# A change to a kernel

A Trainium2 kernel in raw Bass. Each change is traced through the code before it is run; then its result is given, and at the end why.

## The inputs

The reference program's inputs, by name, type and shape:

~~~text
L0_attn_x: float32 [2, 4096, 512]
L0_attn_time_maa_x: float32 [512]
L0_attn_time_maa: float32 [4, 1, 1, 512]
L0_attn_maa_w1: float32 [128, 512]
L0_attn_maa_w2: float32 [4, 32, 512]
L0_attn_decay_w1: float32 [64, 512]
L0_attn_decay_w2: float32 [64, 512]
L0_attn_aaa_w1: float32 [16, 512]
L0_attn_aaa_w2: float32 [16, 512]
L0_attn_kkk_w1: float32 [16, 512]
L0_attn_kkk_w2: float32 [16, 512]
L0_attn_gate_w1: float32 [128, 512]
L0_attn_gate_w2: float32 [128, 512]
L0_attn_ma_w1: float32 [16, 512]
L0_attn_ma_w2: float32 [16, 512]
L0_attn_mk_w1: float32 [16, 512]
L0_attn_mk_w2: float32 [16, 512]
L0_attn_time_decay: float32 [512]
L0_attn_time_faaaa: float32 [512]
L0_attn_time_aaaaa: float32 [512]
L0_attn_time_misc_a: float32 [512]
L0_attn_time_misc_k: float32 [512]
L0_attn_Wr: float32 [512, 512]
L0_attn_Wk: float32 [512, 512]
L0_attn_Wv: float32 [512, 512]
L0_attn_Wo: float32 [512, 512]
L0_attn_ln_w: float32 [512]
L0_attn_ln_b: float32 [512]
L0_ffn_weight_q: int8 [512, 512]
L0_ffn_weight_scale: float32 [512]
L0_ffn_bias: float32 [512]
~~~

## The kernel

This version passes the check below. Parts that the changes do not touch are left out, as marked.

~~~python
from contextlib import ExitStack
import concourse.bass as bass
from concourse import mybir
F32 = mybir.dt.float32
BF16 = mybir.dt.bfloat16
I32 = mybir.dt.int32
ALU = mybir.AluOpType
ACT = mybir.ActivationFunctionType
AX = mybir.AxisListType
P = 128
HS = 32
CHUNK = 32
HALF = CHUNK // 2
TB = 64
# ... lines 15 to 24 left out
def count(i, per_tile, k):
    return i * per_tile + k
def rwkv_ffn_kernel(nc, a, out):
    B, T, C = a["x"].shape
    KB = C // P
    QH = P // HS
# ... lines 31 to 33 left out
    TOK = B * TB
    W = KB * TOK
    NT = T // TB
    assert TOK == P and W == 512 and C % P == 0
    with ExitStack() as ctx:
# ... lines 39 to 46 left out
        w_maa2 = sb("w_maa2", [P, 4, C])
# ... lines 48 to 50 left out
        w2 = sb("w2", [P, 5, C])
        DEC, AAA, MA, KKK, MK = range(5)
        w_gate2 = sb("w_gate2", [P, C])
# ... lines 54 to 58 left out
        ident32 = sb("ident32", [P, HS])
        faaaa_T = sb("faaaa_T", [P, KB, HS])
# ... lines 61 to 75 left out
        mix = sb("mix", [P, KB, B, TB])
        lo = sb("lo", [P, TOK])
        XWA, XK, XV, XRG = range(4)
        xm = [sb(f"xm_{n}", [P, KB, B, TB]) for n in ("wa", "k", "v", "rg")]
        hid = [sb(f"hid_{n}", [P, TOK]) for n in ("wa", "k", "g")]
# ... lines 81 to 90 left out
        r_raw = sb("r_raw", [P, G, CHUNK])
        val = sb("val", [P, W])
        aq = sb("aq", [P, G, 2, CHUNK])
        bt, kt = sb("bt", [P, G, CHUNK]), sb("kt", [P, G, CHUNK])
        spare = w_ffn_int[:].rearrange("p k n two -> p (k n two)").bitcast(F32)
        spare_used = [0]
        def in_spare(groups):
            lo_, hi_ = spare_used[0], spare_used[0] + groups * HS
            assert hi_ <= KB * C * 2
            spare_used[0] = hi_
            return spare[:, lo_:hi_].rearrange("p (g t) -> p g t", t=HS)
        plast = sb("plast", [P, G])
        vT = sb("vT", [P, G, HS])
        bl, kl = in_spare(G), in_spare(G)
        vT_raw = in_spare(G)
        v_sum = sb("v_sum", [P, G])
        qk = in_spare(G)
        qkT = sb("qkT", [P, G, HS])
        rk = sb("rk", [P, G])
        pm = sb("pm", [P, G, 3, CHUNK])
        km = sb("km", [P, G, 3, CHUNK])
        mt = sb("mt", [P, G, CHUNK])
        pt = in_spare(G)
        pw = sb("pw", [P, G, 3, HALF])
        px = pm[:, :, 0, :]
        tx = sb("tx", [P, G, CHUNK])
        te = in_spare(G)
        rhs_sb = sb("rhs_sb", [P, GS, HS])
        u_sb = sb("u_sb", [P, GS, HS])
        state = [sb(f"state{n}", [P, GS, HS]) for n in range(2)]
        s_old = in_spare(GS)
        s_new = in_spare(GS)
        gate = sb("gate", [P, W])
        rkv = sb("rkv", [P, W])
        xres = sb("xres", [P, C])
        y_sb, yc, ysq = sb("y_sb", [P, W]), sb("yc", [P, W]), sb("ysq", [P, W])
        gn_var = sb("gn_var", [P, G])
        gn_rstd = sb("gn_rstd", [P, W])
        bn2, mv2, rs2 = sb("bn2", [P, 6]), sb("mv2", [P, 2]), sb("rs2", [P, 2])
        x2n = sb("x2n", [P, C])
        qs = sb("qs", [P, 3])
        q_bf = sb("q_bf", [P, C], BF16)
        qT = sb("qT", [P, KB, TOK], BF16)
        x2b = sb("x2b", [P, C])
# ... lines 135 to 141 stand in the diff
                             "pool_const", "const_done", "masks_done", "ffn_done"))
        pe_turns = sem("pe_turns")
        (p_xT, p_lo, p_xm, p_hid, p_hg, p_z, p_a, p_ma, p_mk, p_k, p_kkk, p_v, p_r) = (
            sem(f"p_{n}") for n in "xT lo xm hid hg z a ma mk k kkk v r".split())
        (v_st1, v_xn, v_xx, v_mix, v_xm, v_sigc, v_w, v_cum, v_kk, v_sqT, v_kss, v_ss, v_rn, v_kkn, v_a, v_b, v_k1,
         v_wm, v_k, v_q) = (
            sem(f"v_{n}") for n in
            "st1 xn xx mix xm sigc w cum kk sqT kss ss rn kkn a b k1 wm k q".split())
        (a_carry, a_xT, a_lo, a_hid, a_hg, a_z, a_sig, a_a, a_ma, a_mk, a_k, a_sq, a_lnsig, a_p, a_pinv,
         a_lnss, a_rn, a_ew, a_v, a_r) = (
            sem(f"a_{n}") for n in
            "carry xT lo hid hg z sig a ma mk k sq lnsig p pinv lnss rn ew v r".split())
        g_rs1, g_xm, g_k2, g_k3, g_k4, g_b0 = (sem(f"g_{n}") for n in "rs1 xm k2 k3 k4 b0".split())
        (p_sb, p_sk, p_p1, p_p2, p_p3, p_t3, p_t, p_rhs, p_u, p_s, p_g) = (
            sem(f"p_{n}") for n in "sb sk p1 p2 p3 t3 t rhs u s g".split())
        (v_pl, v_vraw, v_vsum, v_vT, v_qkT, v_rk, v_blT, v_klT, v_pm, v_mt, v_km, v_e, v_px, v_p1T, v_te1, v_t1,
         v_p2T, v_t2, v_p3T, v_te, v_t3, v_tx, v_teT, v_t, v_rhs, v_snew, v_state, v_rkv) = (
            sem(f"v_{n}") for n in
            ("pl vraw vsum vT qkT rk blT klT pm mt km e px p1T te1 t1 "
             "p2T t2 p3T te t3 tx teT t rhs snew state rkv").split())
        a_p1, a_p2, a_p3, a_u, a_y, a_g = (sem(f"a_{n}") for n in "p1 p2 p3 u y g".split())
        g_bl, g_kl, g_qk, g_qkf, g_rkv, g_pt, g_ps, g_t0, g_sold = (
            sem(f"g_{n}") for n in "bl kl qk qkf rkv pt ps t0 sold".split())
        p_o, p_qT, p_ffn = (sem(f"p_{n}") for n in "o qT ffn".split())
        (v_ysqT, v_yvar, v_yrs, v_z1, v_z2, v_yg, v_x2, v_st2, v_x2n, v_qs, v_q1, v_q2, v_ffn) = (
            sem(f"v_{n}") for n in "ysqT yvar yrs z1 z2 yg x2 st2 x2n qs q1 q2 ffn".split())
        a_ysq, a_lnv, a_rstd, a_qT = (sem(f"a_{n}") for n in "ysq lnv rstd qT".split())
        g_z3, g_rs2, g_x2b, g_out = (sem(f"g_{n}") for n in "z3 rs2 x2b out".split())
        x_tiles = a["x"].rearrange("b (n t) c -> n b t c", t=TB)
        out_tiles = out.rearrange("b (n t) c -> n b t c", t=TB)
        def rows(name):
            return a[name].rearrange("(k p) n -> p k n", p=P)
        R1 = a["decay_w1"].shape[1]
        R2 = a["aaa_w1"].shape[1]
        RG = a["maa_w2"].shape[1]
        LIN = 64
        assert R1 <= LIN and LIN + 2 * R2 <= ONE_ROW
        mix_loads = [(maa_x[:], a["time_maa_x"]), (maa[:], a["time_maa"]), (w_maa1[:], rows("maa_w1"))]
        mix_padded_loads = [(w_maa2[RG * g:RG * (g + 1), g, :], a["maa_w2"][g]) for g in range(4)] + [
            (w_hwa[:, :, 0:R1], rows("decay_w1")),
            (w_hwa[:, :, LIN:LIN + R2], rows("aaa_w1")),
            (w_hwa[:, :, LIN + R2:LIN + 2 * R2], rows("ma_w1")),
            (w_hk[:, :, 0:R2], rows("kkk_w1")),
            (w_hk[:, :, LIN:LIN + R2], rows("mk_w1")),
        ]
        project_loads = [
            (w_k[:], rows("Wk")),
            (w2[0:R1, DEC, :], a["decay_w2"]),
            (w2[LIN:LIN + R2, AAA, :], a["aaa_w2"]),
            (w2[LIN + R2:LIN + 2 * R2, MA, :], a["ma_w2"]),
            (w2[0:R2, KKK, :], a["kkk_w2"]),
            (w2[LIN:LIN + R2, MK, :], a["mk_w2"]),
            (w2[ONE_ROW:ONE_ROW + 1, DEC, :], a["time_decay"]),
            (w2[ONE_ROW:ONE_ROW + 1, AAA, :], a["time_aaaaa"]),
            (w2[ONE_ROW:ONE_ROW + 1, MA, :], a["time_misc_a"]),
            (w2[ONE_ROW:ONE_ROW + 1, MK, :], a["time_misc_k"]),
            (w_r[:], rows("Wr")), (w_v[:], rows("Wv")), (w_gate1[:], rows("gate_w1")),
        ]
        other_loads = [
            (w_gate2[:], a["gate_w2"]),
# ... lines 202 to 214 left out
        def quad(h):
            return slice(HS * h, HS * h + HS)
        def half(h):
            return slice(GH * h, GH * h + GH)
        def step_half(h):
            return slice(SH * h, SH * h + SH)
# ... lines 221 to 229 left out
        def solutions(bank):
            return bank[:, U_AT:].rearrange("p (g t) -> p g t", t=HS)
# ... lines 232 to 276 left out
        def _(pool):
# ... lines 278 to 285 left out
            def constants():
                pool.memset(w_maa2[:], 0.0).then_inc(zeroed, 1)
                pool.memset(w_hwa[:], 0.0).then_inc(zeroed, 1)
                pool.memset(w_hk[:], 0.0).then_inc(zeroed, 1)
                pool.memset(w2[:], 0.0).then_inc(zeroed, 1)
# ... lines 291 to 329 left out
            def mixed_inputs(i, first, last):
                for n in range(first, last + 1):
                    pool.wait_ge(v_xm, count(i, 4, n + 1))
                    add(xm[n][:], xm[n][:], xT[:, :, :, 1:]).then_inc(g_xm, 1)
            def key_gate(i):
# ... lines 335 to 337 left out
                pool.wait_ge(a_k, count(i, 1, 1))
# ... lines 339 to 363 left out
            def weighted_bonus(m):
                pool.wait_ge(v_qkT, count(m, 1, 1))
                by_block = qkT[:].rearrange("p (k n) t -> p k n t", k=KB)
                mul(by_block, by_block, faaaa_T[:].unsqueeze(2).to_broadcast([P, KB, B * NC, HS])).then_inc(g_qkf, 1)
            def bonus_values(m):
                pool.wait_ge(v_rk, count(m, 1, 1))
                mul(qkT[:], vT_raw, rk[:].unsqueeze(2).to_broadcast([P, G, HS])).then_inc(g_rkv, 1)
            def decayed_state(m, c, h):
                pool.wait_ge(v_state, count(m, STEPS, step(c, h)))
                s = step_half(h)
                pl = plast[:].rearrange("p (g c) -> p g c", c=NC)[:, s, c:c + 1].to_broadcast([P, SH, HS])
# ... lines 375 to 387 left out
            def tile_step(i, mix=True, project=True, solve=True, finish=True):
# ... lines 389 to 408 left out
                if mix:
                    mixed_inputs(j, XWA, XK)
                if finish:
                    norm2_rstd(n)
                if mix:
                    mixed_inputs(j, XV, XV)
# ... lines 415 to 419 left out
                if mix:
                    mixed_inputs(j, XRG, XRG)
# ... lines 422 to 437 left out
        def _(act):
            def run(out_, in_, func, **kw):
                return nc.scalar.activation(out_, in_, func, **kw)
            def front_transposed(i):
                act.wait_ge(g_xm, count(i, 4, 0))
                act.wait_ge(v_mix, count(i, 1, 0))
                run(xT[:, :, :, 0:1], xT[:, :, :, TB:TB + 1], ACT.Copy).then_inc(a_carry, 1)
                act.wait_ge(a_carry, count(i, 1, 1))
                act.wait_ge(p_xT, count(i, 1, 1))
                run(xT[:, :, :, 1:], fb[0][:].rearrange("p (k b t) -> p k b t", k=KB, b=B),
                    ACT.Copy).then_inc(a_xT, 1)
            def low_rank(i):
                act.wait_ge(p_lo, count(i, 1, 1))
                run(lo[:], fb[1][:, 0:TOK], ACT.Tanh).then_inc(a_lo, 1)
            def hidden(i, n):
                act.wait_ge(p_hid, count(i, 2, n + 1))
                bank = fb[n]
                run(hid[n][0:LIN, :], bank[0:LIN, 0:TOK], ACT.Tanh)
                run(hid[n][LIN:, :], bank[LIN:, 0:TOK], ACT.Identity, bias=one_row[LIN:, :]).then_inc(a_hid, 1)
            def gate_hidden(i):
                act.wait_ge(p_hg, count(i, 1, 1))
                run(hid[2][:], fb[1][:, 0:TOK], ACT.Tanh).then_inc(a_hg, 1)
            def keys(i):
                act.wait_ge(p_k, count(i, 1, 1))
                act.wait_ge(g_k4, count(i, 1, 0))
                run(kraw[:], fb[0][:], ACT.Copy).then_inc(a_k, 1)
            def decay_gate(i):
                act.wait_ge(p_z, count(i, 1, 1))
                run(z[:], fb[2][:], ACT.Copy).then_inc(a_z, 1)
                run(sig[:], fb[2][:], ACT.Sigmoid).then_inc(a_sig, 1)
            def squares(i):
                act.wait_ge(v_kk, count(i, 1, 1))
                act.wait_ge(v_sqT, count(i, 1, 0))
                run(sq[:], kk[:], ACT.Square).then_inc(a_sq, 1)
            def a_gate(i):
                act.wait_ge(p_a, count(i, 1, 1))
                act.wait_ge(v_b, count(i, 1, 0))
                run(ga[:], fb[0][:], ACT.Sigmoid).then_inc(a_a, 1)
            def ma_gate(i):
                act.wait_ge(p_ma, count(i, 1, 1))
                run(gma[:], fb[1][:], ACT.Sigmoid).then_inc(a_ma, 1)
            def mk_gate(i):
                act.wait_ge(p_mk, count(i, 1, 1))
                run(gmk[:], fb[0][:], ACT.Sigmoid).then_inc(a_mk, 1)
            def log_sigmoid(i):
                act.wait_ge(v_sigc, count(i, 1, 1))
                run(lnsig[:], lnsig[:], ACT.Ln).then_inc(a_lnsig, 1)
            def log_squares(i):
                act.wait_ge(v_ss, count(i, 1, 1))
                run(kss[:], kss[:], ACT.Ln, scale=SS_SCALE).then_inc(a_lnss, 1)
            def exponentials(i):
                act.wait_ge(a_lnss, count(i, 1, 1))
                run(kss[:], kss[:], ACT.Exp, scale=-0.5, bias=ss_shift[:]).then_inc(a_rn, 1)
                act.wait_ge(v_cum, count(i, 1, 1))
                run(pinv[:], cum[:], ACT.Exp, scale=-DECAY_SCALE).then_inc(a_pinv, 1)
                cum_c = cum[:].rearrange("p (g t) -> p g t", t=CHUNK)
                act.wait_ge(v_pl, count(i, 1, 0))
                run(pdec[:, :, 1:], cum_c, ACT.Exp, scale=DECAY_SCALE).then_inc(a_p, 1)
            def key_decay(i):
                act.wait_ge(v_wm, count(i, 1, 1))
                run(z[:], z[:], ACT.Exp).then_inc(a_ew, 1)
            def queries(i):
                act.wait_ge(p_r, count(i, 1, 1))
                act.wait_ge(v_q, count(i, 1, 0))
                run(r_raw[:], fb[1][:].rearrange("p (g t) -> p g t", t=CHUNK), ACT.Copy).then_inc(a_r, 1)
            def values(i):
                act.wait_ge(p_v, count(i, 1, 1))
                act.wait_ge(v_vraw, count(i, 1, 0))
                run(val[:], fb[2][:], ACT.Copy).then_inc(a_v, 1)
            def power(m, h, ready, done):
                act.wait_ge(ready, count(m, 2, h + 1))
                run(pw[:, half(h), 0, :], stacked(rb[h], 3)[:, :, 0, :], ACT.Copy).then_inc(done, 1)
            def power1(m, h):
                act.wait_ge(p_p1, count(m, 2, h + 1))
                act.wait_ge(g_t0, count(m, 2, h + 1))
                run(pw[:, half(h), 0, :], stacked(rb[h], 2)[:, :, 0, :], ACT.Copy).then_inc(a_p1, 1)
            def solution(m, c, h):
                act.wait_ge(p_u, count(m, STEPS, step(c, h)))
                run(u_sb[:, step_half(h)], solutions(step_bank(c, h)), ACT.Copy).then_inc(a_u, 1)
            def outputs(m, c, h):
                act.wait_ge(v_snew, count(m, STEPS, step(c, h)))
                act.wait_ge(v_z1, count(m, 1, 0))
                run(y_sb[:].rearrange("p (g c t) -> p g c t", c=NC, t=CHUNK)[:, step_half(h), c, :],
                    step_part(step_bank(c, h), OUT), ACT.Copy).then_inc(a_y, 1)
# ... lines 522 to 528 stand in the diff
                run(ysq[:], y_sb[:], ACT.Square).then_inc(a_ysq, 1)
            def log_variance(n):
                act.wait_ge(v_yvar, count(n, 1, 1))
                run(gn_var[:], gn_var[:], ACT.Ln, scale=1.0 / HS, bias=gn_eps[:]).then_inc(a_lnv, 1)
            def inverse_deviation(n):
                act.wait_ge(a_lnv, count(n, 1, 1))
                run(gn_var[:], gn_var[:], ACT.Exp, scale=-0.5).then_inc(a_rstd, 1)
            def quantised(n):
                act.wait_ge(p_qT, count(n, 1, 1))
                run(qT[:], ob[:].bitcast(BF16)[:, 0:W].rearrange("p (k t) -> p k t", k=KB),
                    ACT.Copy).then_inc(a_qT, 1)
            def tile_step(i, mix=True, project=True, solve=True, finish=True):
                j, m, n = i + 1, i - 1, i - 2
                if finish:
                    squared_heads(n)
                if project:
                    keys(i)
                    squares(i)
                    decay_gate(i)
                    a_gate(i)
                if project:
                    ma_gate(i)
                    mk_gate(i)
                if solve:
                    power1(m, 0)
                    power1(m, 1)
                if finish:
                    log_variance(n)
                if project:
                    log_sigmoid(i)
                if mix:
                    front_transposed(j)
                if solve:
                    power(m, 0, p_p2, a_p2)
                if project:
                    log_squares(i)
                if solve:
                    power(m, 1, p_p2, a_p2)
                if finish:
                    inverse_deviation(n)
                if solve:
                    power(m, 0, p_p3, a_p3)
                if project:
                    exponentials(i)
# ... lines 573 to 595 left out
                    quantised(n)
                if mix:
                    hidden(j, 1)
                if solve:
                    for h in range(2):
                        outputs(m, 1, h)
            act.wait_ge(const_done, 1)
            tile_step(-1, project=False, solve=False, finish=False)
            tile_step(0, solve=False, finish=False)
            act.wait_ge(ffn_done, 1)
            tile_step(1, finish=False)
            with act.Fori(2, NT - 1) as i:
                tile_step(i)
            tile_step(NT - 1, mix=False)
            tile_step(NT, mix=False, project=False)
            tile_step(NT + 1, mix=False, project=False, solve=False)
        @block.vector
        def _(dve):
            V = nc.vector
            def tt(out_, in0, in1, op):
                return V.tensor_tensor(out_, in0, in1, op)
            def by_chunk(t):
                return t[:].rearrange("p (g t) -> p g t", t=CHUNK)
            def norm_input(i):
                dve.wait_ge(x_loaded, count(i, 32, 32))
                V.bn_stats(bn1[:], xin[:]).then_inc(v_st1, 1)
                dve.wait_ge(v_st1, count(i, 3, 1))
                V.memset(rs1[:], 0.0)
                V.bn_aggr(mv1[:], bn1[:]).then_inc(v_st1, 1)
                dve.wait_ge(v_st1, count(i, 3, 2))
                V.tensor_scalar(rs1[:, 0:1], mv1[:, 1:2], LN_EPS, None, ALU.add).then_inc(v_st1, 1)
            def normalised(i):
                dve.wait_ge(g_rs1, count(i, 1, 1))
                dve.wait_ge(p_xT, count(i, 1, 0))
                V.tensor_scalar(xn[:], xin[:], mv1[:, 0:1], rs1[:, 1:2], ALU.subtract,
                                ALU.mult).then_inc(v_xn, 1)
            def shift_mix(i):
                dve.wait_ge(a_xT, count(i, 1, 1))
                tt(xx[:], xT[:, :, :, 0:TB], xT[:, :, :, 1:], ALU.subtract).then_inc(v_xx, 1)
                dve.wait_ge(v_xx, count(i, 1, 1))
                for k in range(KB):
                    ins = V.scalar_tensor_tensor(mix[:, k], xx[:, k], maa_x[:, k:k + 1], xT[:, k, :, 1:],
                                                 ALU.mult, ALU.add)
                ins.then_inc(v_mix, 1)
            def mixed_inputs(i, first, last):
                for n in range(first, last + 1):
                    dve.wait_ge(p_xm, count(i, 4, n + 1))
                    g = (1, 2, 3, 0)[n]
                    bank = fb[MIX_BANK[n]]
                    for k in range(KB):
                        ins = V.scalar_tensor_tensor(
                            xm[n][:, k], bank[:, k * TOK:(k + 1) * TOK].rearrange("p (b t) -> p b t", b=B),
                            maa[:, g, k:k + 1], xx[:, k], ALU.add, ALU.mult)
                    ins.then_inc(v_xm, 1)
            def removal_keys(i):
                dve.wait_ge(p_kkk, count(i, 1, 1))
                dve.wait_ge(a_k, count(i, 1, 1))
                tt(kk[:], fb[1][:], kraw[:], ALU.add).then_inc(v_kk, 1)
            def decay_sums(i):
                dve.wait_ge(a_sig, count(i, 1, 1))
                V.tensor_scalar(lnsig[:], sig[:], SIG_FLOOR, None, ALU.max).then_inc(v_sigc, 1)
                V.tensor_tensor_scan(cum[:], chunk_reset[:], sig[:], 0.0, ALU.mult, ALU.add).then_inc(v_cum, 1)
            def key_norm(i):
                dve.wait_ge(a_sq, count(i, 1, 1))
                V.transpose(by_chunk(rn), by_chunk(sq)).then_inc(v_sqT, 1)
                dve.wait_ge(v_sqT, count(i, 1, 1))
                V.tensor_reduce(kss[:], by_chunk(rn), AX.X, ALU.add).then_inc(v_kss, 1)
                dve.wait_ge(v_kss, count(i, 1, 1))
                V.tensor_scalar(kss[:], kss[:], KK_FLOOR, None, ALU.max).then_inc(v_ss, 1)
            def key_gate(i):
                dve.wait_ge(a_ma, count(i, 1, 1))
                dve.wait_ge(g_k4, count(i, 1, 0))
                V.scalar_tensor_tensor(kmod[:], gma[:], -1.0, ga[:], ALU.add, ALU.mult).then_inc(v_k1, 1)
            def key_decay(i):
                dve.wait_ge(a_lnsig, count(i, 1, 1))
                tt(z[:], z[:], lnsig[:], ALU.min).then_inc(v_w, 1)
                dve.wait_ge(v_w, count(i, 1, 1))
                dve.wait_ge(a_mk, count(i, 1, 1))
                V.scalar_tensor_tensor(z[:], z[:], -0.5, gmk[:], ALU.add, ALU.mult).then_inc(v_wm, 1)
            def removal_directions(i):
                dve.wait_ge(a_rn, count(i, 1, 1))
                V.transpose(by_chunk(rn), kss[:].unsqueeze(2).to_broadcast([P, G, CHUNK])).then_inc(v_rn, 1)
                dve.wait_ge(v_rn, count(i, 1, 1))
                tt(kk[:], kk[:], rn[:], ALU.mult).then_inc(v_kkn, 1)
            def undecayed(i):
                dve.wait_ge(g_b0, count(i, 1, 1))
                dve.wait_ge(a_pinv, count(i, 1, 1))
                V.scalar_tensor_tensor(bt[:], by_chunk(ga), -1.0, by_chunk(pinv), ALU.mult,
                                       ALU.mult).then_inc(v_b, 1)
                dve.wait_ge(g_k4, count(i, 1, 1))
                tt(kt[:], by_chunk(kmod), by_chunk(pinv), ALU.mult).then_inc(v_k, 1)
            def decayed(i):
                dve.wait_ge(v_kkn, count(i, 1, 1))
                dve.wait_ge(a_p, count(i, 1, 1))
                dve.wait_ge(p_rhs, count(i, STEPS, 0))
                tt(aq[:, :, 0, :], by_chunk(kk), pdec[:, :, 0:CHUNK], ALU.mult).then_inc(v_a, 1)
                dve.wait_ge(a_r, count(i, 1, 1))
# ... lines 693 to 696 left out
            def token_major_values(m):
# ... lines 698 to 702 left out
                V.scalar_tensor_tensor(vT[:], v_sum[:].unsqueeze(2).to_broadcast([P, G, HS]), -1.0 / HS, vT_raw,
# ... lines 704 to 782 left out
            def head_norm(n):
# ... lines 784 to 788 left out
                for k in range(KB):
                    c = slice(k * TOK, (k + 1) * TOK)
# ... lines 791 to 793 left out
            def gate_heads(n):
                dve.wait_ge(g_z3, count(n, 1, 1))
                dve.wait_ge(a_g, count(n, 1, 1))
                tt(yc[:], yc[:], gate[:], ALU.mult).then_inc(v_yg, 1)
# ... lines 798 to 826 left out
            def tile_step(i, mix=True, project=True, solve=True, finish=True):
# ... lines 828 to 837 left out
                if project:
                    removal_keys(i)
# ... lines 840 to 880 left out
                if mix:
                    mixed_inputs(j, XWA, XWA)
# ... lines 883 to 888 left out
                if mix:
                    mixed_inputs(j, XK, XK)
# ... lines 891 to 894 left out
                if mix:
                    mixed_inputs(j, XV, XV)
# ... lines 897 to 906 left out
                if mix:
                    mixed_inputs(j, XRG, XRG)
# ... lines 909 to 919 left out
            dve.wait_ge(loaded, LOADED)
            V.tensor_copy(w_ffn[:], w_ffn_int[:, :, :, 0]).then_inc(ffn_done, 1)
            dve.wait_ge(ffn_done, 1)
            V.memset(te, 0.0)
            V.transpose(faaaa_T[:], faaaa[:].unsqueeze(2).to_broadcast([P, KB, HS])).then_inc(ffn_done, 1)
            dve.wait_ge(masks_done, 1)
            tile_step(1, finish=False)
            with dve.Fori(2, NT - 1) as i:
                tile_step(i)
            tile_step(NT - 1, mix=False)
            tile_step(NT, mix=False, project=False)
            tile_step(NT + 1, mix=False, project=False, solve=False)
        @block.tensor
        def _(pe):
            mm = nc.tensor.matmul
            def full(bank, weights, x, blocks, n=TOK):
                for o in blocks:
                    for k in range(KB):
                        ins = mm(bank[:, o * n:(o + 1) * n], weights[:, k, o * P:(o + 1) * P],
                                 x[:, k].rearrange("p b t -> p (b t)"), start=(k == 0), stop=(k == KB - 1))
                return ins
            def second(bank, weights, hidden, blocks):
                for o in blocks:
                    ins = mm(bank[:, o * TOK:(o + 1) * TOK], weights[:, o * P:(o + 1) * P], hidden[:],
                             start=True, stop=True)
                return ins
            def systems(groups):
                return [(n, g, quad(h)) for n, g in groups for h in range(QH)]
            def half_systems(h):
                return systems([(n, GH * h + n) for n in range(GH)])
            def part_of(all_systems, part):
                size = len(all_systems) // 2
                return all_systems[part * size:(part + 1) * size]
            def step_systems(c, h):
                return systems([(j, (SH * h + j) * NC + c) for j in range(SH)])
            def hold():
                pe.sem_inc(pe_turns, 1)
            def transposed_input(i):
                pe.wait_ge(v_xn, count(i, 1, 1))
                pe.wait_ge(a_mk, count(i, 1, 0))
                for k in range(KB):
                    ins = nc.tensor.transpose(fb[0][:, k * TOK:(k + 1) * TOK], xn[:, k * P:(k + 1) * P], ident[:])
                ins.then_inc(p_xT, 1)
            def low_rank(i):
# ... lines 964 to 984 stand in the diff
            def keys(i, blocks):
                if blocks[0] == 0:
                    pe.wait_ge(a_hid, count(i, 2, 1))
                    pe.wait_ge(g_xm, count(i, 4, XK + 1))
# ... lines 989 to 1012 stand in the diff
                ins = second(fb[1], w2[:, MA, :], hid[0], blocks)
                if blocks[-1] == KB - 1:
                    ins.then_inc(p_ma, 1)
            def mk_gate(i, blocks):
                if blocks[0] == 0:
                    pe.wait_ge(a_a, count(i, 1, 1))
                ins = second(fb[0], w2[:, MK, :], hid[1], blocks)
                if blocks[-1] == KB - 1:
                    ins.then_inc(p_mk, 1)
            def queries(i, blocks):
                if blocks[0] == 0:
                    pe.wait_ge(g_xm, count(i, 4, XRG + 1))
                    pe.wait_ge(a_ma, count(i, 1, 1))
                ins = full(fb[1], w_r, xm[XRG], blocks)
                if blocks[-1] == KB - 1:
# ... lines 1028 to 1033 stand in the diff
                    pe.wait_ge(g_xm, count(i, 4, XV + 1))
                    pe.wait_ge(a_sig, count(i, 1, 1))
                ins = full(fb[2], w_v, xm[XV], blocks)
                if blocks[-1] == KB - 1:
                    ins.then_inc(p_v, 1)
# ... lines 1039 to 1045 stand in the diff
                for n, g, q in part_of(half_systems(h), part):
                    ins = mm(bank[q, 64 * n:64 * n + 64], keys_[q, g, :],
                             aq[q, g].rearrange("p j t -> p (j t)"), start=True, stop=True)
                return ins
            def scores_b(m, h, part):
                if h == 0 and part == 0:
                    pe.wait_ge(v_q, count(m, 1, 1))
                    pe.wait_ge(a_y, count(m, STEPS, 0))
                    hold()
                ins = scores(rb[h], h, part, bt)
                if part == 1:
                    ins.then_inc(p_sb, 1)
            def scores_k(m, h, part):
                if h == 0 and part == 0:
                    pe.wait_ge(v_k, count(m, 1, 1))
                    hold()
                ins = scores(rb[2 + h], h, part, kt)
                if part == 1:
                    ins.then_inc(p_sk, 1)
            def power1(m, h, part):
                if part == 0:
                    pe.wait_ge(g_pt, count(m, 2, h + 1))
                    pe.wait_ge(g_ps, count(m, 2, h + 1))
                    hold()
                for n, g, q in part_of(half_systems(h), part):
                    ins = mm(rb[h][q, CHUNK * n:CHUNK * (n + 1)], pt[q, g, :],
                             pw[q, g, 0:2].rearrange("p j t -> p (j t)"), start=True, stop=True)
                if part == 1:
                    ins.then_inc(p_p1, 1)
            def square_and_apply(m, h, part, transposed, sums, done):
                if part == 0:
                    pe.wait_ge(transposed, count(m, 2, h + 1))
                    pe.wait_ge(sums, count(m, 2, h + 1))
                    hold()
                for n, g, q in part_of(half_systems(h), part):
                    ins = mm(rb[h][q, 3 * HALF * n:3 * HALF * (n + 1)], pt[q, g, :],
                             pw[q, g].rearrange("p j t -> p (j t)"), start=True, stop=True)
                if part == 1:
                    ins.then_inc(done, 1)
            def power2(m, h, part):
                if part == 0:
                    pe.wait_ge(g_t0, count(m, 2, h + 1))
                square_and_apply(m, h, part, v_p1T, v_te1, p_p2)
            def power3(m, h, part):
                square_and_apply(m, h, part, v_p2T, v_t1, p_p3)
            def half_inverse(m, h, part):
# ... lines 1092 to 1095 left out
                for n, g, q in part_of(half_systems(h), part):
                    ins = mm(rb[h][q, CHUNK * n:CHUNK * (n + 1)], pt[q, g, :],
# ... lines 1098 to 1100 left out
            def inverse(m, h, part):
# ... lines 1102 to 1105 left out
                for n, g, q in part_of(half_systems(h), part):
                    ins = mm(rb[h][q, HALF * n:HALF * (n + 1)], pt[q, g, :], pw[q, g, 2, :], start=True, stop=True)
                if part == 1:
                    ins.then_inc(p_t, 1)
            def from_values(m, c, h, part):
# ... lines 1111 to 1118 left out
                for j, g, q in part_of(step_systems(c, h), part):
                    mm(bank[q, 3 * CHUNK * j:3 * CHUNK * (j + 1)], vT[q, g, :], km[q, g].rearrange("p j t -> p (j t)"),
                       start=(j == 0), stop=False, skip_group_check=True)
            def from_state(m, c, h):
# ... lines 1123 to 1125 left out
                for j, g, q in step_systems(c, h):
                    ins = mm(bank[q, 3 * CHUNK * j:3 * CHUNK * j + 2 * CHUNK], old[q, SH * h + j, :],
                             aq[q, g].rearrange("p j t -> p (j t)"), start=False, stop=False, skip_group_check=True)
                ins.then_inc(p_rhs, 1)
            def solve_step(m, c, h):
                bank = step_bank(c, h)
                pe.wait_ge(v_t, count(m, 2, h + 1))
                pe.wait_ge(v_rhs, count(m, STEPS, step(c, h)))
                hold()
                for j, g, q in step_systems(c, h):
                    ins = mm(bank[q, U_AT + HS * j:U_AT + HS * (j + 1)], tx[q, g, :], rhs_sb[q, SH * h + j, :],
                             start=False, stop=True, skip_group_check=True)
                ins.then_inc(p_u, 1)
            def from_solutions(m, c, h):
                bank = step_bank(c, h)
                if c == 0 and h == 0:
                    pe.wait_ge(v_blT, count(m, 1, 1))
                pe.wait_ge(a_u, count(m, STEPS, step(c, h)))
                hold()
                for j, g, q in step_systems(c, h):
                    ins = mm(bank[q, 3 * CHUNK * j + CHUNK:3 * CHUNK * (j + 1)], u_sb[q, SH * h + j, :],
                             pm[q, g, 1:3].rearrange("p j t -> p (j t)"), start=False, stop=True,
                             skip_group_check=True)
                ins.then_inc(p_s, 1)
            def project_out(n, blocks):
                if blocks[0] == 0:
                    pe.wait_ge(v_yg, count(n, 1, 1))
                    pe.wait_ge(v_ffn, count(n, 1, 0))
                for k in blocks:
                    ins = mm(ob[:], yc[:, k * TOK:(k + 1) * TOK], w_o[:, k, :], start=(k == 0), stop=(k == KB - 1))
                if blocks[-1] == KB - 1:
                    ins.then_inc(p_o, 1)
            def quantised(n):
                pe.wait_ge(v_q2, count(n, 1, 1))
                for k in range(KB):
                    ins = nc.tensor.transpose(ob[:].bitcast(BF16)[:, k * TOK:(k + 1) * TOK],
                                              q_bf[:, k * P:(k + 1) * P], ident_bf[:])
                ins.then_inc(p_qT, 1)
            def feed_forward(n):
                pe.wait_ge(a_qT, count(n, 1, 1))
                for k in range(KB):
                    ins = mm(ob[:], qT[:, k, :], w_ffn[:, k, :], start=(k == 0), stop=(k == KB - 1))
                ins.then_inc(p_ffn, 1)
            def tile_step(i, mix=True, project=True, solve=True, finish=True):
                j, m, n = i + 1, i - 1, i - 2
                if project:
                    keys(i, [0])
                    keys(i, [1])
                    keys(i, [2])
                    keys(i, [3])
                if solve:
# ... lines 1177 to 1192 stand in the diff
                if project:
                    ma_gate(i, [0, 1])
                    ma_gate(i, [2, 3])
                    mk_gate(i, [0, 1])
                if solve:
                    scores_k(m, 1, 0)
                    scores_k(m, 1, 1)
                    power1(m, 0, 0)
                if project:
                    mk_gate(i, [2, 3])
                    queries(i, [0])
                if solve:
                    power1(m, 0, 1)
                    power1(m, 1, 0)
                    power1(m, 1, 1)
                if mix:
                    transposed_input(j)
                if project:
                    queries(i, [1])
                    queries(i, [2])
                if solve:
                    power2(m, 0, 0)
                    power2(m, 0, 1)
                    power2(m, 1, 0)
                if project:
                    queries(i, [3])
                    values(i, [0])
                if solve:
                    power2(m, 1, 1)
                    power3(m, 0, 0)
                    power3(m, 0, 1)
                if project:
                    values(i, [1])
                    values(i, [2])
                if solve:
                    power3(m, 1, 0)
                    power3(m, 1, 1)
                    half_inverse(m, 0, 0)
                if project:
                    values(i, [3])
                if mix:
                    low_rank(j)
                if solve:
                    half_inverse(m, 0, 1)
                    half_inverse(m, 1, 0)
# ... lines 1238 to 1253 stand in the diff
                    inverse(m, 0, 1)
                    inverse(m, 1, 0)
                    inverse(m, 1, 1)
                if finish:
                    project_out(n, [1])
                    project_out(n, [2])
                if solve:
                    from_state(m, 0, 0)
                    from_state(m, 0, 1)
                    from_values(m, 1, 0, 0)
# ... lines 1264 to 1278 stand in the diff
                    from_values(m, 1, 1, 1)
                    from_solutions(m, 0, 0)
# ... lines 1281 to 1296 stand in the diff
                    solve_step(m, 1, 1)
                    from_solutions(m, 1, 0)
                    from_solutions(m, 1, 1)
                if finish:
                    quantised(n)
                if mix:
                    hidden(j, 1)
                if finish:
                    feed_forward(n)
            pe.wait_ge(const_done, 1)
            pe.wait_ge(mix_loaded, MIX_LOADED)
            tile_step(-1, project=False, solve=False, finish=False)
            pe.wait_ge(project_loaded, PROJECT_LOADED)
            tile_step(0, solve=False, finish=False)
            pe.wait_ge(loaded, LOADED)
            pe.wait_ge(ffn_done, 1)
            tile_step(1, finish=False)
            with pe.Fori(2, NT - 1) as i:
                tile_step(i)
            tile_step(NT - 1, mix=False)
            tile_step(NT, mix=False, project=False)
            tile_step(NT + 1, mix=False, project=False, solve=False)
def kernel(**inputs):
    import numpy as np
    import concourse.bacc as bacc
    from concourse.bass_utils import run_bass_kernel_spmd
    def turned(v):
        return np.ascontiguousarray(np.asarray(v).T)
    def by_channel(v):
        v = np.asarray(v)
        v = v.reshape(*v.shape[:-1], v.shape[-1] // P, P)
        return np.ascontiguousarray(np.moveaxis(v, -1, 0))
    given = {n.removeprefix("L0_attn_").removeprefix("L0_ffn_"): np.asarray(v) for n, v in inputs.items()}
    laid = {}
    for n, v in given.items():
        if n in ("maa_w1", "decay_w1", "aaa_w1", "kkk_w1", "gate_w1", "ma_w1", "mk_w1", "Wr", "Wk", "Wv", "Wo",
                 "weight_q"):
            v = turned(v)
        elif n == "time_maa":
            v = by_channel(v.reshape(4, -1))
        elif n in ("time_maa_x", "time_faaaa", "ln_w", "ln_b"):
            v = by_channel(v)
        elif n in ("time_decay", "time_aaaaa", "time_misc_a", "time_misc_k"):
            v = v.reshape(1, -1)
# ... lines 1341 to 1350 left out
~~~

## The check

Each version is built for the chip and then run in the instruction-level simulator with its race detector on. The run must end, and the outputs must be finite and agree with the reference within bounds. A version can fail by a data race, a semaphore race, a deadlock, NaN or inf, wrong values, a read of memory that it has not written, or a refusal by the build. The simulator fills memory that was never written with NaN and refuses most reads of bytes that still belong to an earlier tile. The race detector takes semaphore waits and drains, with what follows from them, as order. Queue order serves between TensorE's matmuls and transposes, except in the row-tile case below; on another engine it does not order a compute instruction's write after an earlier compute instruction's read, whatever the distance. It also counts as data races, when nothing orders them, two engines on one PSUM bank and 32-partition quadrant, reads included; two matmuls from different row tiles of one tiling mode into one bank and quadrant; and two Pool instructions in which different Q7 cores both read or both write the same 16 partitions, the cores being counted from each operand's start partition. A wait on an engine's compute instruction covers its earlier compute instructions. Most reads of SBUF or PSUM bytes last written under another tensor's name are refused, padding included.

## Change 1, to the kernel above

~~~diff
--- before.py
+++ after.py
@@ -135,7 +135,7 @@
         o_sb = sb("o_sb", [P, C])
         banks = [ctx.enter_context(nc.psum_tensor(f"bank{n}", [P, 512], F32)) for n in range(8)]
         fb, ob, rb = banks[:3], banks[3], banks[4:]
-        MIX_BANK = (2, 0, 2, 2)
+        MIX_BANK = (2, 0, 2, 0)
         (x_loaded, res_loaded, stored, mix_loaded, project_loaded, loaded, zeroed, pool_const, const_done, masks_done,
          ffn_done) = (
             sem(n) for n in ("x_loaded", "res_loaded", "stored", "mix_loaded", "project_loaded", "loaded", "zeroed",
@@ -522,7 +522,7 @@
             def output_gate(m):
                 act.wait_ge(p_g, count(m, 1, 1))
                 act.wait_ge(v_yg, count(m, 1, 0))
-                run(gate[:], fb[0][:], ACT.Copy).then_inc(a_g, 1)
+                run(gate[:], fb[1][:], ACT.Copy).then_inc(a_g, 1)
             def squared_heads(n):
                 act.wait_ge(a_y, count(n, STEPS, STEPS))
                 act.wait_ge(v_ysqT, count(n, 1, 0))
@@ -964,21 +964,26 @@
                 pe.wait_ge(v_mix, count(i, 1, 1))
                 pe.wait_ge(a_r, count(i, 1, 0))
                 full(fb[1], w_maa1, mix, [0]).then_inc(p_lo, 1)
-            def mixed_input(i, n, blocks):
+            def mixed_pair(i, first, blocks):
                 if blocks[0] == 0:
-                    if n == XWA:
+                    if first == XWA:
                         pe.wait_ge(a_lo, count(i, 1, 1))
                         pe.wait_ge(a_v, count(i, 1, 0))
-                    if n == XV:
-                        pe.wait_ge(v_xm, count(i, 4, XWA + 1))
-                    if n == XRG:
-                        pe.wait_ge(v_xm, count(i, 4, XV + 1))
-                ins = second(fb[MIX_BANK[n]], w_maa2[:, (1, 2, 3, 0)[n], :], lo, blocks)
-                if blocks[-1] == KB - 1:
-                    ins.then_inc(p_xm, 1)
+                    if first == XV:
+                        pe.wait_ge(v_xm, count(i, 4, XK + 1))
+                for o in blocks:
+                    for n in (first, first + 1):
+                        g = (1, 2, 3, 0)[n]
+                        rows_ = slice(RG * g, RG * (g + 1))
+                        ins = mm(fb[MIX_BANK[n]][:, o * TOK:(o + 1) * TOK], w_maa2[rows_, g, o * P:(o + 1) * P],
+                                 lo[rows_, :], start=True, stop=True)
+                        if o == KB - 1:
+                            ins.then_inc(p_xm, 1)
             def hidden(i, n):
                 x, w = ((xm[XWA], w_hwa), (xm[XK], w_hk))[n]
                 pe.wait_ge(g_xm, count(i, 4, n + 1))
+                if n == 0:
+                    pe.wait_ge(v_xm, count(i, 4, XRG + 1))
                 if n == 1:
                     pe.wait_ge(a_hg, count(i, 1, 0))
                 full(fb[n], w, x, [0]).then_inc(p_hid, 1)
@@ -989,24 +994,24 @@
                 ins = full(fb[0], w_k, xm[XK], blocks)
                 if blocks[-1] == KB - 1:
                     ins.then_inc(p_k, 1)
-            def removal_keys(i, blocks):
+            def removal_keys_and_a_gate(i, blocks):
                 if blocks[0] == 0:
                     pe.wait_ge(a_hid, count(i, 2, 2))
-                ins = second(fb[1], w2[:, KKK, :], hid[1], blocks)
-                if blocks[-1] == KB - 1:
-                    ins.then_inc(p_kkk, 1)
+                    pe.wait_ge(a_k, count(i, 1, 1))
+                for o in blocks:
+                    at, col = slice(o * TOK, (o + 1) * TOK), slice(o * P, (o + 1) * P)
+                    ins = mm(fb[1][:, at], w2[0:HS, KKK, col], hid[1][0:HS, :], start=True, stop=True)
+                    if o == KB - 1:
+                        ins.then_inc(p_kkk, 1)
+                    ins = mm(fb[0][:, at], w2[LIN:, AAA, col], hid[0][LIN:, :], start=True, stop=True)
+                    if o == KB - 1:
+                        ins.then_inc(p_a, 1)
             def decay_gate(i, blocks):
                 if blocks[0] == 0:
                     pe.wait_ge(v_xm, count(i, 4, XRG + 1))
                 ins = second(fb[2], w2[:, DEC, :], hid[0], blocks)
                 if blocks[-1] == KB - 1:
                     ins.then_inc(p_z, 1)
-            def a_gate(i, blocks):
-                if blocks[0] == 0:
-                    pe.wait_ge(a_k, count(i, 1, 1))
-                ins = second(fb[0], w2[:, AAA, :], hid[0], blocks)
-                if blocks[-1] == KB - 1:
-                    ins.then_inc(p_a, 1)
             def ma_gate(i, blocks):
                 if blocks[0] == 0:
                     pe.wait_ge(v_kk, count(i, 1, 1))
@@ -1028,6 +1033,7 @@
                     ins.then_inc(p_r, 1)
             def gate_hidden(i):
                 pe.wait_ge(a_r, count(i, 1, 1))
+                pe.wait_ge(a_g, count(i, 1, 0))
                 full(fb[1], w_gate1, xm[XRG], [0]).then_inc(p_hg, 1)
             def values(i, blocks):
                 if blocks[0] == 0:
@@ -1039,7 +1045,7 @@
             def output_gate(m, blocks):
                 if blocks[0] == 0:
                     pe.wait_ge(a_hg, count(m, 1, 1))
-                ins = second(fb[0], w_gate2, hid[2], blocks)
+                ins = second(fb[1], w_gate2, hid[2], blocks)
                 if blocks[-1] == KB - 1:
                     ins.then_inc(p_g, 1)
             def scores(bank, h, part, keys_):
@@ -1177,16 +1183,14 @@
                     scores_b(m, 0, 0)
                     scores_b(m, 0, 1)
                 if project:
-                    removal_keys(i, [0, 1])
-                    removal_keys(i, [2, 3])
+                    removal_keys_and_a_gate(i, [0, 1])
+                    removal_keys_and_a_gate(i, [2, 3])
                     decay_gate(i, [0, 1])
                 if solve:
                     scores_b(m, 1, 0)
                     scores_b(m, 1, 1)
                 if project:
                     decay_gate(i, [2, 3])
-                    a_gate(i, [0, 1])
-                    a_gate(i, [2, 3])
                 if solve:
                     scores_k(m, 0, 0)
                     scores_k(m, 0, 1)
@@ -1238,16 +1242,14 @@
                     half_inverse(m, 1, 1)
                     from_values(m, 0, 0, 0)
                 if mix:
-                    mixed_input(j, XWA, [0, 1])
-                    mixed_input(j, XWA, [2, 3])
-                    mixed_input(j, XK, [0, 1])
+                    mixed_pair(j, XWA, [0, 1])
                 if solve:
                     from_values(m, 0, 0, 1)
                     from_values(m, 0, 1, 0)
                     from_values(m, 0, 1, 1)
                     inverse(m, 0, 0)
                 if mix:
-                    mixed_input(j, XK, [2, 3])
+                    mixed_pair(j, XWA, [2, 3])
                 if finish:
                     project_out(n, [0])
                 if solve:
@@ -1264,15 +1266,14 @@
                 if finish:
                     project_out(n, [3])
                 if mix:
-                    mixed_input(j, XV, [0, 1])
+                    mixed_pair(j, XV, [0, 1])
                 if solve:
                     from_values(m, 1, 0, 1)
                     solve_step(m, 0, 0)
                     solve_step(m, 0, 1)
                     from_values(m, 1, 1, 0)
                 if mix:
-                    mixed_input(j, XV, [2, 3])
-                    pe.wait_ge(v_xm, count(j, 4, XK + 1))
+                    mixed_pair(j, XV, [2, 3])
                 if solve:
                     output_gate(m, [0, 1])
                     output_gate(m, [2, 3])
@@ -1281,16 +1282,10 @@
                     from_solutions(m, 0, 1)
                 if project:
                     gate_hidden(i)
-                if mix:
-                    mixed_input(j, XRG, [0, 1])
                 if solve:
                     from_state(m, 1, 0)
                     from_state(m, 1, 1)
                     solve_step(m, 1, 0)
-                if mix:
-                    mixed_input(j, XRG, [2, 3])
-                if solve:
-                    pe.wait_ge(a_g, count(m, 1, 1))
                 if mix:
                     hidden(j, 0)
                 if solve:
~~~

### Trace

1. The hunks, in order.
- `MIX_BANK`: the XRG mix moves from fb[2] to fb[0].
- ACT `output_gate` reads fb[1] instead of fb[0].
- `mixed_pair` replaces `mixed_input`: 32-row matmuls alternate between fb[2] and fb[0], counted on p_xm.
- `hidden(i, 0)` gains a wait for v_xm = 4 of its tile.
- `removal_keys_and_a_gate` merges two functions: fb[1] from rows 0..31, fb[0] from rows 64..127; p_kkk, p_a.
- `gate_hidden` gains a wait on a_g.
- PE `output_gate` writes fb[1].
- The PE order in `tile_step` changes, and two waits go: v_xm at XK+1 and a_g of tile m.

2. Are the short operands complete? `w_maa2[RG * g:RG * (g + 1), g, :]` is the only non-zero band of plane g, so using just those rows drops only zeros. The first 128 columns of `w_maa1` feed `lo`, and four bands fit 128 partitions, which matches RG = 32. Starts are then 32, 64, 96, 0, which the Trainium skill's page on TensorE allows for row tiles. For KKK, `LIN + 2 * R2 <= ONE_ROW` with ONE_ROW at most 127 gives R2 <= 31, so rows 0..31 hold all of KKK. AAA occupies 64..64+R2-1 plus ONE_ROW, which is at least 64. `w2[LIN:, AAA, col]` and `hid[0][LIN:, :]` cover it, and `w2` was zeroed. Values hold.

3. Do two row tiles of one mode meet in one bank? XWA has g = 1 (rows 32) in fb[2]; XK has g = 2 (rows 64) in fb[0]. XV has g = 3 in fb[2], XRG g = 0 in fb[0]. Inside a pair the banks differ. Between pairs PE executes `pe.wait_ge(v_xm, count(i, 4, XK + 1))`, so DVE has finished both reads, each behind p_xm. The merged removal/a-gate matmuls go to fb[1] and fb[0], again apart. None of these banks has two row tiles open.

4. Can p_xm = 1 be met by the wrong matmul? At o = 3, XWA increments first and XK second. They are in different row tiles, but the TensorE page states that matmuls start and end in program order. The first increment is therefore XWA's.

5. fb[0] and fb[2] over a tile. `removal_keys_and_a_gate` waits a_hid = 2 for fb[1], where hidden(i, 1) lay, and a_k for fb[0], where keys lay. `mk_gate` then waits a_a; `transposed_input` waits a_mk; the chain a_xT, v_mix, p_lo, a_lo precedes `mixed_pair(XWA)`. Its `a_v` at count(j,1,0) = i+1 frees fb[2] from values(i). hidden(j, 0) writes fb[0] after v_xm = 4, so after the XRG read. These close.

6. Could the moved waits lock? The XV pair now needs v_xm = 2 before `solve_step(m, 0, 0)`. The old wait for it stood after `solve_step(m, 0, 1)`. DVE work before XK could use only p_rhs of chunk 0, whose from_state calls still stand earlier; p_u is read by ACT. XWA's p_xm now comes after `inverse(m, 0, 0)`, and hidden(j, 0) needs XRG before `solve_step(m, 1, 1)`. The DVE lines 840 to 906 that settle these are left out. ACT must likewise run output_gate(m) before gate_hidden(i), which sits in left-out lines 573 to 595. No cycle is shown by the printed lines.

7. fb[1], steady tile, i = 2: queries(2) writes it, low_rank(3) waits `a_r` at count(3,1,0) = 3 and overwrites it, and mixed_pair(3, XWA) waits a_lo = 4. Only then does output_gate(1) write fb[1]. gate_hidden(2) waits `a_g` at count(2,1,0) = 2, which is output_gate(1)'s copy. hidden(3, 1) waits a_hg = 3. All ordered.

8. First tiles: in tile 0 there is no solve, and a_g >= 0 holds at once. In tile 1, output_gate(0) follows the mix chain, and gate_hidden(1) needs a_g = 1. Fine. The removed a_g wait is covered in tiles with project; in tile NT nothing follows on fb[1].

9. Last projecting tile, `tile_step(NT - 1, mix=False)`. Here project and solve are on and mix is off. `queries(NT-1)` writes fb[1], and ACT copies it out with `run(r_raw[:], fb[1][:]...)`, raising a_r to NT. low_rank and mixed_pair, which carried the a_r and a_lo waits, do not run. What then stands before `second(fb[1], w_gate2, hid[2], blocks)`? Only `pe.wait_ge(a_hg, count(m, 1, 1))`, which is NT-1: the gate copy of tile NT-2, made in the preceding step. `gate_hidden(NT-1)` waits a_r, but it comes after output_gate in PE order.

10. Does another wait imply the copy? The a_p3 copies and the exponentials precede the left-out ACT lines where queries must lie. `decayed(i)` on DVE waits a_r, but first `dve.wait_ge(p_rhs, count(i, STEPS, 0))`, which needs from_state(m, 1, 1), and that is issued after output_gate. So that DVE path cannot carry the order. a_u is first waited on in from_solutions(m, 0, 0), also after output_gate. The remaining path is key_decay's a_ew through Pool and g_k4 to `undecayed`, then v_t or v_rhs. It helps only if ACT issues queries before key_decay and DVE or Pool does that work early enough; those lines are left out.

11. Before the change output_gate used fb[0], whose preceding reader there was ACT's mk_gate copy. That copy stands before power1, whose result the solve chain consumes, so the old bank was covered without a wait. The new bank's reader sits later in ACT's queue. The move therefore loses its cover when mix is off and project is on.

12. Weighing. The banks and operands of the mixes hold. Lock-up needs an unfavourable order in unseen lines. The first fault forecast is in tile NT-1: PE writes fb[1] for output_gate while ACT's copy of queries out of fb[1] is ordered with it by no printed wait, a PSUM data race. Only an indirect path through left-out lines could spare it.

Verdict before the run: it fails with a data race (chance of passing: 38 in 100).

### Result

The version failed with a data race.

~~~text
RaceCondition: Single-core race (core 0)
WRITE(xm_rg) without proper synchronization with prior op READ(xm_rg) which is PE instruction #125, but this WRITE is only synchronized with PE instructions through #124.
Prior Instruction I-2159 :  PE Matmult wait:S[a_g]>=0 out=[dt.float32@bank1_set:[[512, 128], [1, 128]]] in=[dt.float32@xm_rg_set:[[512, 128], [1, 128]], dt.float32@w_gate1_set:[[512, 128], [1, 128]]] start_tensor_calc=True stop_tensor_calc=False tile_size=(128, 128) tile_position=(0, 0) 
Current Instruction I-1129 : DVE TensorScalarPtr wait:S[p_xm]>=8 out=[dt.float32@xm_rg_set:[[512, 128], [1, 128]]] in=[dt.float32@bank0_set:[[512, 128], [1, 128]], dt.float32@maa_set:[[16, 128], [1, 1]], dt.float32@xx_set:[[512, 128], [1, 128]]] op0=AluOpType.add reverse0=False op1=AluOpType.mult reverse1=False apply_transpose=False is_tensor_scalar_addr=False is_scalar_tensor_tensor=True is_tensor_tensor_scan=False negate_second_output=False 
~~~

## Trying a fix

The DVE instruction is `mixed_inputs` for XRG of tile 1, since `count(1, 4, 4)` is 8, and it writes `xm_rg`. PE instruction #125 is a matmul of `gate_hidden(0)`, whose wait is `a_g` >= 0. The write is ordered only through #124. Before the change, `mixed_input(j, XRG, ...)` followed `gate_hidden(i)` on PE, so its `p_xm` covered that read. `mixed_pair(j, XV, ...)` now raises the fourth `p_xm` earlier. The repair must order each DVE write of `xm[XRG]` after the previous tile's gate matmuls. `p_hg` counts those, so a DVE wait for `count(i, 1, 0)` supplies it and keeps the paired order. The bank `output_gate` now uses has the same kind of lost cover, as step 9 found: at NT-1 nothing printed orders the `a_r` copy. A project-only `a_r` wait mends that.

~~~diff
--- before.py
+++ after.py
@@ -641,4 +641,6 @@
                 for n in range(first, last + 1):
                     dve.wait_ge(p_xm, count(i, 4, n + 1))
+                    if n == XRG:
+                        dve.wait_ge(p_hg, count(i, 1, 0))
                     g = (1, 2, 3, 0)[n]
                     bank = fb[MIX_BANK[n]]
@@ -1276,4 +1278,6 @@
                     mixed_pair(j, XV, [2, 3])
                 if solve:
+                    if project:
+                        pe.wait_ge(a_r, count(i, 1, 1))
                     output_gate(m, [0, 1])
                     output_gate(m, [2, 3])
~~~

The `p_hg` wait closes the read of `xm_rg`; the old order already put DVE's XRG step behind `gate_hidden`. The `a_r` wait repeats the count `low_rank(j)` uses and is absent at tile NT, where no further query copy exists. A lock-up remains possible if ACT's left-out order puts its gate copy late, because `gate_hidden` now needs `a_g`. A later race hidden by the first is the other risk. Passing is more likely than not. Chance of passing: 80 in 100.

The patched version passed the check.

The run confirms that the two waits together leave no race, deadlock or wrong value for the check to find; the patched version was not run on a chip. The `p_hg` wait cures the reported fault: it puts DVE's XRG mix after the preceding `gate_hidden`, as the old order did. The `a_r` wait adds order only where mix is off, since `low_rank(j)` already waited for that count. No run tested it alone, so its need is not proven.

## Why change 1 failed

The deciding rule comes from the check's text: a wait on an engine's compute instruction covers its earlier compute instructions, not its later ones. `xm[XRG]` is a single buffer for all tiles. What protected it in `tile_step(0)` before the change was only the place of the last mix matmuls on PE, behind `gate_hidden(i)`; no wait named that reader.

A chip could be harmed too: the Trainium skill's architecture page calls unsynced concurrent access to one memory a real hazard, and nothing stops DVE overwriting inputs before PE reads them.

The trace in hindsight. The outcome came by a wrong cause. Step 12 places "the first fault forecast is in tile NT-1"; the reported fault stands already at tile 0's `gate_hidden`, on `xm_rg`, not fb[1]. Step 8 looked at that function's wait in the first tiles, "a_g >= 0 holds at once", but only for its bank; no step asked who overwrites its operand. Steps 9 to 11, which decided the forecast, describe a likely second race on fb[1] in tile NT-1. No run reported it, and the patched version puts `pe.wait_ge(a_r, count(i, 1, 1))` before `output_gate` against it. Step 12's "The banks and operands of the mixes hold" rested, for the operands, on a check of the matmul operands alone; `xm[XRG]`, which the XRG mix writes, did not hold. Steps 6 and 10 rested partly on left-out lines. The patched version settles step 6's doubt: with the same PE order it did not deadlock.

To carry over. When a producer's matmuls move earlier on PE's queue, check each wait on their semaphore for PE reads and writes that it used to cover and that now stand after those matmuls, including reads of SBUF operands that another engine overwrites, not only the banks. Each needs an order from some other wait, direct or implied.
